# A change to a kernel

A Trainium2 kernel in Tile for eight cores. Each change is traced through the code before it is run; then its result is given, and at the end why.

## The inputs

From the reference program:

~~~python
kernel_name = 'mk_flamingo_gated_d1_seqx_r8_e5e71d'
~~~

The reference program's inputs, by name, type and shape, before any split over the cores:

~~~text
x: bfloat16 [32, 128, 128]
ctx_2048: bfloat16 [32, 128, 256]
mask_BxS2_fk1: bfloat16 [32, 128]
g_xattn: bfloat16 [1]
g_ffn: bfloat16 [1]
L0_xattn_W_src: bfloat16 [256, 256]
L0_xattn_b_src: bfloat16 [256]
L0_xattn_W_tgt: bfloat16 [128, 128]
L0_xattn_b_tgt: bfloat16 [128]
L0_xattn_W_out: bfloat16 [128, 256]
L0_xattn_b_out: bfloat16 [128]
L0_ffn_router_w: bfloat16 [8, 128]
L0_ffn_w1: bfloat16 [8, 128, 512]
L0_ffn_w2: bfloat16 [8, 512, 128]
~~~

## The kernel

This version passes the check below.

~~~python
import concourse.bass as bass
from concourse import mybir
BF = mybir.dt.bfloat16
F32 = mybir.dt.float32
AF = mybir.ActivationFunctionType
OP = mybir.AluOpType
AX = mybir.AxisListType
ALL = ("core_a", "core_b", "hbm")
NEG = -30000.0
def input_shard_spec():
    return {
        "x": (ALL, None, None),
        "ctx_2048": (ALL, None, None),
        "mask_BxS2_fk1": (ALL, None),
    }
def kernel(tc, ins, outs):
    nc = tc.nc
    out = outs[0][:, :, :]
    ins = {k: (v[:] if len(v.shape) == 1 else v[tuple(slice(None) for _ in v.shape)]) for k, v in ins.items()}
    NB = 4
    with (
        tc.sbuf_pool(name="const", bufs=1) as cp,
        tc.sbuf_pool(name="work", bufs=2) as wp,
        tc.psum_pool(name="ps", bufs=2) as pp,
    ):
        def sm(dt=F32):
            return pp.tile([128, 512 if dt == F32 else 1024], dt, name="sm", bufs=4)
        x_sb = cp.tile([128, NB, 128], BF, name="x_sb")
        nc.sync.dma_start(out=x_sb[:], in_=ins["x"].rearrange("b t d -> t b d"))
        ws_sb = cp.tile([128, 2, 256], BF, name="ws_sb")
        nc.scalar.dma_start(out=ws_sb[:], in_=ins["L0_xattn_W_src"].rearrange("(k o) f -> o k f", o=128))
        ctx_sb = cp.tile([128, NB, 256], BF, name="ctx_sb")
        nc.sync.dma_start(out=ctx_sb[:], in_=ins["ctx_2048"].rearrange("b s f -> s b f"))
        wt_sb = cp.tile([128, 128], BF, name="wt_sb")
        nc.scalar.dma_start(out=wt_sb[:], in_=ins["L0_xattn_W_tgt"])
        wo_sb = cp.tile([128, 256], BF, name="wo_sb")
        nc.scalar.dma_start(out=wo_sb[:], in_=ins["L0_xattn_W_out"])
        nc.scalar.preload_act_table_set("natural_log_exp_and_others")
        ident = cp.tile([128, 128], BF, name="ident")
        nc.vector.memset(ident[:], 0.0)
        nc.gpsimd.affine_select(
            out=ident[:], in_=ident[:], compare_op=OP.not_equal, fill=1.0, base=0,
            pattern=[[-1, 128]], channel_multiplier=1,
        )
        mrow = cp.tile([1, NB, 128], BF, name="mrow")
        nc.gpsimd.dma_start(out=mrow[:], in_=ins["mask_BxS2_fk1"].unsqueeze(0))
        bcol = cp.tile([128, 3], BF, name="bcol")
        nc.gpsimd.dma_start(out=bcol[:, 0:2], in_=ins["L0_xattn_b_src"].rearrange("(k p) -> p k", p=128))
        btc = cp.tile([128, 1], BF, name="btc")
        nc.gpsimd.dma_start(out=btc[:], in_=ins["L0_xattn_b_tgt"].unsqueeze(1))
        brow = cp.tile([1, 128], BF, name="brow")
        nc.gpsimd.dma_start(out=brow[:], in_=ins["L0_xattn_b_out"].unsqueeze(0))
        gcol = cp.tile([128, 2], BF, name="gcol")
        nc.gpsimd.dma_start(out=gcol[:, 0:1], in_=ins["g_xattn"].partition_broadcast(128))
        nc.gpsimd.dma_start(out=gcol[:, 1:2], in_=ins["g_ffn"].partition_broadcast(128))
        rw_sb = cp.tile([8, 128], BF, name="rw_sb")
        nc.gpsimd.dma_start(out=rw_sb[:], in_=ins["L0_ffn_router_w"])
        w1_sb = [cp.tile([128, 2, 512], BF, name=f"w1_{i}") for i in range(4)]
        w2_sb = [cp.tile([128, 2, 4, 128], BF, name=f"w2_{i}") for i in range(4)]
        for i in range(4):
            es = slice(2 * i, 2 * i + 2)
            nc.sync.dma_start(out=w1_sb[i][:], in_=ins["L0_ffn_w1"][es].rearrange("e d h -> d e h"))
            nc.sync.dma_start(out=w2_sb[i][:], in_=ins["L0_ffn_w2"][es].rearrange("e (p c) d -> p e c d", c=4))
        ones = cp.tile([128, 128], BF, name="ones")
        nc.vector.memset(ones[:], 1.0)
        epsc = cp.tile([128, 1], F32, name="epsc")
        nc.vector.memset(epsc[:], 1e-5)
        hmf = cp.tile([128, 8, 128], BF, name="hmf")
        V = cp.tile([128, NB, 8, 17], BF, name="V")
        selr = cp.tile([8, 8, 128], BF, name="selr")
        def stats(src, mv):
            st = wp.tile([128, 6], F32, name="st", bufs=4)
            nc.vector.bn_stats(st[:], src)
            nc.vector.bn_aggr(mv, st[:])
        def rstd(mv, n, name):
            ln = wp.tile([128, n], F32, name="ln" + name)
            nc.scalar.activation(ln[:], mv[:, :, 1], AF.Ln, bias=epsc[:])
            rs = wp.tile([128, n], F32, name="rs" + name)
            nc.scalar.activation(rs[:], ln[:], AF.Exp, scale=-0.5)
            return rs
        mv1 = cp.tile([128, NB, 2], F32, name="mv1")
        for b in range(NB):
            stats(x_sb[:, b, :], mv1[:, b, :])
        rs1 = rstd(mv1, NB, "1")
        xn = cp.tile([128, NB, 128], BF, name="xn")
        for b in range(NB):
            nc.vector.tensor_scalar(
                xn[:, b, :], x_sb[:, b, :], mv1[:, b, 0:1], rs1[:, b:b + 1], op0=OP.subtract, op1=OP.mult
            )
        pw = sm(BF)
        for j in range(2):
            for k in range(2):
                o = (j * 2 + k) * 128
                nc.tensor.transpose(pw[:, o:o + 128], ws_sb[:, k, j * 128:(j + 1) * 128], ident[:])
        wsb = cp.tile([128, 512], BF, name="wsb")
        nc.scalar.copy(wsb[:], pw[:, 0:512])
        nc.tensor.transpose(pw[:, 512:640], wt_sb[:], ident[:])
        for j in range(2):
            nc.tensor.transpose(pw[:, 640 + j * 128:768 + j * 128], wo_sb[:, j * 128:(j + 1) * 128], ident[:])
        wtb = cp.tile([128, 384], BF, name="wtb")
        nc.vector.tensor_copy(wtb[:], pw[:, 512:896])
        def wsT(j, k):
            o = (j * 2 + k) * 128
            return wsb[:, o:o + 128]
        wtT = wtb[:, 0:128]
        woT = [wtb[:, 128:256], wtb[:, 256:384]]
        pc = sm(BF)
        cT = cp.tile([128, 2, NB, 128], BF, name="cT")
        for j in range(2):
            for b in range(NB):
                o = (j * 4 + b) * 128
                nc.tensor.transpose(pc[:, o:o + 128], ctx_sb[:, b, j * 128:(j + 1) * 128], ident[:])
        for j in range(2):
            nc.scalar.copy(cT[:, j].rearrange("p b s -> p (b s)"), pc[:, j * 512:(j + 1) * 512])
        bcf = cp.tile([128, 2], F32, name="bcf")
        nc.vector.tensor_copy(bcf[:, 0:1], bcol[:, 0:1])
        nc.vector.tensor_copy(bcf[:, 1:2], btc[:])
        pk = sm()
        for j in range(2):
            nc.tensor.matmul(pk[:], wsT(j, 0), cT[:, j].rearrange("p b s -> p (b s)"), start=(j == 0), stop=(j == 1))
        KT = cp.tile([128, NB, 128], BF, name="KT")
        nc.scalar.activation(KT[:].rearrange("p b s -> p (b s)"), pk[:], AF.Identity, bias=bcf[:, 0:1])
        pm = sm()
        for b in range(NB):
            nc.tensor.matmul(pm[:, b:b + 1], mrow[:, b, :], ones[0:1, 0:1], start=True, stop=True)
        mbias = cp.tile([128, NB], F32, name="mbias")
        nc.vector.tensor_scalar(mbias[:], pm[:, 0:NB], 0.0, NEG, op0=OP.is_equal, op1=OP.mult)
        pm2 = sm()
        nc.tensor.matmul(pm2[:], ones[0:1, :], mrow[:].rearrange("p b s -> p (b s)"), start=True, stop=True)
        tmb = cp.tile([128, NB * 128], BF, name="tmb")
        nc.scalar.copy(tmb[:], pm2[:])
        mbrow = cp.tile([1, NB, 128], BF, name="mbrow")
        nc.vector.tensor_scalar(mbrow[:], mrow[:], 0.0, NEG, op0=OP.is_equal, op1=OP.mult)
        nc.gpsimd.memset(hmf[:], 0.25)
        nc.gpsimd.affine_select(
            out=hmf[:], in_=hmf[:], compare_op=OP.is_ge, fill=0.0, base=0,
            pattern=[[-16, 8], [0, 128]], channel_multiplier=1,
        )
        nc.gpsimd.affine_select(
            out=hmf[:], in_=hmf[:], compare_op=OP.is_ge, fill=0.0, base=15,
            pattern=[[16, 8], [0, 128]], channel_multiplier=-1,
        )
        nc.gpsimd.memset(selr[:], 1.0)
        nc.gpsimd.affine_select(
            out=selr[:], in_=selr[:], compare_op=OP.is_equal, fill=0.0, base=0,
            pattern=[[-1, 8], [0, 128]], channel_multiplier=1,
        )
        nc.gpsimd.memset(V[:, :, :, 16], 1.0)
        xnT = cp.tile([128, NB, 128], BF, name="xnT")
        px = sm(BF)
        for b in range(NB):
            nc.tensor.transpose(px[:, b * 128:(b + 1) * 128], xn[:, b, :], ident[:])
        nc.vector.tensor_copy(xnT[:].rearrange("p b t -> p (b t)"), px[:, 0:512])
        pq = sm()
        nc.tensor.matmul(pq[:], wtT, xnT[:].rearrange("p b t -> p (b t)"), start=True, stop=True)
        QT = cp.tile([128, NB, 128], BF, name="QT")
        for g in range(2):
            gs = slice(g * 256, g * 256 + 256)
            nc.vector.scalar_tensor_tensor(
                QT[:, 2 * g:2 * g + 2, :].rearrange("p b t -> p (b t)"), pq[:, gs], bcf[:, 1:2], tmb[:, gs],
                op0=OP.add, op1=OP.mult,
            )
        pv = sm()
        for b in range(NB):
            for j in range(2):
                nc.tensor.matmul(
                    pv[:, b * 128:(b + 1) * 128], cT[:, j, b, :], wsT(j, 1), start=(j == 0), stop=(j == 1)
                )
        nc.scalar.copy(V[:, :, :, 0:16], pv[:].rearrange("p (b h d) -> p b h d", b=NB, h=8))
        gt = cp.tile([128, 2], F32, name="gt")
        nc.scalar.activation(gt[:], gcol[:], AF.Exp, scale=2.0)
        nc.vector.tensor_scalar_add(gt[:], gt[:], 1.0)
        nc.vector.reciprocal(gt[:], gt[:])
        nc.vector.tensor_scalar(gt[:], gt[:], -2.0, 1.0, op0=OP.mult, op1=OP.add)
        pr = sm()
        nc.tensor.matmul(pr[0:1, 0:128], bcol[:, 1:2], woT[1], start=True, stop=True)
        crow = cp.tile([1, 128], BF, name="crow")
        nc.vector.tensor_tensor(crow[:], pr[0:1, 0:128], brow[:], op=OP.add)
        x2nT = cp.tile([128, NB, 128], BF, name="x2nT")
        acc = cp.tile([128, NB, 128], F32, name="acc")
        cw = cp.tile([128, NB, 8], F32, name="cw")
        qes, nmTs = {}, {}
        def scores_max(b):
            qe = wp.tile([128, 8, 128], BF, name="qe", bufs=4)
            qes[b] = qe
            nc.vector.tensor_tensor(
                qe[:], QT[:, b, :].unsqueeze(1).broadcast_to([128, 8, 128]), hmf[:], op=OP.mult
            )
            S = pp.tile([128, 8, 128], F32, name="big", bufs=2)
            for g in range(2):
                nc.tensor.matmul(
                    S[:, g * 4:g * 4 + 4, :], ones[0:1, :],
                    mbrow[:, b, :].unsqueeze(1).broadcast_to([1, 4, 128]), start=True, stop=False,
                )
                for h in range(g * 4, g * 4 + 4):
                    nc.tensor.matmul(S[:, h, :], qe[:, h, :], KT[:, b, :], start=False, stop=(h % 4 == 3))
            nm = wp.tile([128, 8], BF, name="nm")
            nc.vector.tensor_reduce(nm[:], S[:], axis=AX.X, op=OP.max, negate=True)
            pn = sm(BF)
            nc.tensor.transpose(pn[0:8, 0:128], nm[:], ident[:])
            nmT = wp.tile([8, 128], BF, name="nmT", bufs=4)
            nmTs[b] = nmT
            nc.scalar.copy(nmT[:], pn[0:8, 0:128])
        def probs_u(b, pu):
            qe, nmT = qes[b], nmTs[b]
            ST = pp.tile([128, 8, 128], F32, name="big", bufs=2)
            for g in range(2):
                gs = slice(g * 4, g * 4 + 4)
                nc.tensor.matmul(ST[:, gs, :], KT[:, b, :], qe[:, gs, :], start=True, stop=False)
                for h in range(g * 4, g * 4 + 4):
                    nc.tensor.matmul(ST[:, h, :], selr[:, h, :], nmT[:], start=False, stop=(h % 4 == 3))
            P = wp.tile([128, 8, 128], BF, name="P", bufs=3)
            nc.scalar.activation(P[:], ST[:], AF.Exp, bias=mbias[:, b:b + 1])
            o = (b % 2) * 136
            for h in range(8):
                nc.tensor.matmul(
                    pu[:, o + h * 17:o + h * 17 + 17], P[:, h, :], V[:, b, h, :], start=True, stop=True
                )
        def attn_tail(g, pu):
            u3 = pu[:, 0:272].rearrange("p (h d) -> p h d", d=17)
            rd = wp.tile([128, 16], F32, name="rd")
            nc.vector.reciprocal(rd[:], u3[:, :, 16])
            un = wp.tile([128, 16, 16], BF, name="un")
            nc.vector.tensor_tensor(
                un[:], u3[:, :, 0:16], rd[:].unsqueeze(2).broadcast_to([128, 16, 16]), op=OP.mult
            )
            pt = sm(BF)
            for i in range(2):
                nc.tensor.transpose(
                    pt[:, i * 128:(i + 1) * 128], un[:, 8 * i:8 * i + 8].rearrange("p h d -> p (h d)"), ident[:]
                )
            uT = wp.tile([128, 256], BF, name="uT")
            nc.scalar.copy(uT[:], pt[:, 0:256])
            pa = sm()
            for i in range(2):
                b = 2 * g + i
                r = slice(i * 128, i * 128 + 128)
                nc.tensor.matmul(pa[:, r], xnT[:, b, :], woT[0], start=True, stop=False)
                nc.tensor.matmul(pa[:, r], ones[0:1, :], crow[:], start=False, stop=False)
                nc.tensor.matmul(pa[:, r], uT[:, r], woT[1], start=False, stop=True)
            bs = slice(2 * g, 2 * g + 2)
            nc.vector.scalar_tensor_tensor(
                acc[:, bs, :].rearrange("p b d -> p (b d)"), pa[:, 0:256], gt[:, 0:1],
                x_sb[:, bs, :].rearrange("p b d -> p (b d)"), op0=OP.mult, op1=OP.add,
            )
            mv = wp.tile([128, 2, 2], F32, name="mv2")
            for i in range(2):
                stats(acc[:, 2 * g + i, :], mv[:, i, :])
            rs = rstd(mv, 2, "2")
            x2n = wp.tile([128, 2, 128], BF, name="x2n")
            for i in range(2):
                nc.vector.tensor_scalar(
                    x2n[:, i, :], acc[:, 2 * g + i, :], mv[:, i, 0:1], rs[:, i:i + 1], op0=OP.subtract, op1=OP.mult
                )
            pt2 = sm(BF)
            for i in range(2):
                nc.tensor.transpose(pt2[:, i * 128:(i + 1) * 128], x2n[:, i, :], ident[:])
            nc.vector.tensor_copy(x2nT[:, bs, :].rearrange("p b t -> p (b t)"), pt2[:, 0:256])
        rwT = cp.tile([128, 8], BF, name="rwT")
        def router(g):
            pl = sm()
            for i in range(2):
                nc.tensor.matmul(pl[:, i * 8:i * 8 + 8], x2nT[:, 2 * g + i, :], rwT[:], start=True, stop=True)
            lg = wp.tile([128, 2, 8], F32, name="lg")
            nc.vector.tensor_copy(lg[:].rearrange("p b e -> p (b e)"), pl[:, 0:16])
            m8 = wp.tile([128, 2, 8], F32, name="m8")
            dl = wp.tile([128, 2, 8], F32, name="dl")
            mr = wp.tile([128, 2, 8], F32, name="mr")
            for i in range(2):
                nc.vector.max(m8[:, i, :], lg[:, i, :])
            nc.vector.tensor_tensor(dl[:], lg[:], m8[:, :, 0:1].broadcast_to([128, 2, 8]), op=OP.subtract)
            th = wp.tile([128, 2, 8], F32, name="th")
            nc.scalar.activation(th[:], dl[:], AF.Tanh, scale=0.5)
            nc.vector.memset(m8[:, :, 2:8], 3.0e38)
            for i in range(2):
                nc.vector.match_replace(mr[:, i, :], m8[:, i, :], lg[:, i, :], -3.0e38)
            sel = wp.tile([128, 2, 8], F32, name="sel")
            nc.vector.tensor_tensor(sel[:], mr[:], lg[:], op=OP.not_equal)
            den = wp.tile([128, 2, 8], F32, name="den")
            nc.vector.tensor_scalar(den[:], th[:], -1.0, 1.0, op0=OP.mult, op1=OP.add)
            nc.vector.reciprocal(den[:], den[:])
            ex = wp.tile([128, 2, 8], F32, name="ex")
            nc.vector.scalar_tensor_tensor(ex[:], th[:], 1.0, den[:], op0=OP.add, op1=OP.mult)
            es = wp.tile([128, 2, 8], F32, name="es")
            nc.vector.tensor_tensor(es[:], ex[:], sel[:], op=OP.mult)
            s1 = wp.tile([128, 2, 2], F32, name="s1")
            nc.vector.tensor_reduce(s1[:, 0, :], ex[:], axis=AX.X, op=OP.add)
            nc.vector.tensor_reduce(s1[:, 1, :], es[:], axis=AX.X, op=OP.add)
            s2 = wp.tile([128, 2], F32, name="s2")
            nc.vector.scalar_tensor_tensor(s2[:], s1[:, 0, :], 1e-9, s1[:, 1, :], op0=OP.mult, op1=OP.add)
            nc.vector.reciprocal(s2[:], s2[:])
            nc.vector.scalar_tensor_tensor(
                cw[:, 2 * g:2 * g + 2, :], es[:], gt[:, 1:2], s2[:].unsqueeze(2).broadcast_to([128, 2, 8]),
                op0=OP.mult, op1=OP.mult,
            )
        every = [cp.tile([128, 8, 2, 128], BF, name=f"every{g}") for g in range(2)]
        mine = [cp.tile([128, 2, 128], BF, name=f"mine{g}") for g in range(2)]
        def ffn(g):
            bs = slice(2 * g, 2 * g + 2)
            for e in range(8):
                w1, w2 = w1_sb[e // 2], w2_sb[e // 2]
                hp = pp.tile([128, 4, 256], F32, name="big", bufs=2)
                for c in range(4):
                    nc.tensor.matmul(
                        hp[:, c, :], w1[:, e % 2, c::4], x2nT[:, bs, :].rearrange("p b t -> p (b t)"),
                        start=True, stop=True,
                    )
                hs = wp.tile([128, 4, 256], BF, name="hs", bufs=3)
                nc.scalar.activation(hs[:], hp[:], AF.Gelu)
                yp = sm()
                for i in range(2):
                    for c in range(4):
                        nc.tensor.matmul(
                            yp[:, i * 128:i * 128 + 128], hs[:, c, i * 128:i * 128 + 128], w2[:, e % 2, c, :],
                            start=(c == 0), stop=(c == 3),
                        )
                for i in range(2):
                    b = 2 * g + i
                    dst = mine[g][:, i, :] if e == 7 else acc[:, b, :]
                    nc.vector.scalar_tensor_tensor(
                        dst, yp[:, i * 128:i * 128 + 128], cw[:, b, e:e + 1], acc[:, b, :], op0=OP.mult, op1=OP.add
                    )
        out_v = out.rearrange("(r g b) t d -> g t r b d", g=2, b=2)
        def exchange(g):
            with tc.collective(replica_groups=[list(range(8))], shared_outs=[every[g][:]], sems=1) as cc:
                (recv,) = cc.sems
                inc = cc.remote_dma_broadcast_einops(
                    every[g][:].rearrange("p r b d -> p r (b d)"), mine[g][:].rearrange("p b d -> p (b d)"),
                    remote_sem=recv, repeat="R p f -> S p R f",
                )
                cc.wait_inc(recv, inc, acquire=[every[g][:]])
            for i in range(2):
                nc.sync.dma_start(out=out_v[g][:, :, i, :], in_=every[g][:, :, i, :])
        scores_max(0)
        scores_max(1)
        puA = sm()
        probs_u(0, puA)
        probs_u(1, puA)
        scores_max(2)
        scores_max(3)
        attn_tail(0, puA)
        prw = sm(BF)
        nc.tensor.transpose(prw[:, 0:8], rw_sb[:], ident[0:8, 0:8])
        nc.vector.tensor_copy(rwT[:], prw[:, 0:8])
        puB = sm()
        probs_u(2, puB)
        probs_u(3, puB)
        attn_tail(1, puB)
        router(0)
        router(1)
        ffn(0)
        exchange(0)
        ffn(1)
        exchange(1)
~~~

## The check

Each version is built for the chip and then run in the instruction-level simulator with its race detector on. The run must end, and the outputs must be finite and agree with the reference within bounds. A version can fail by a data race, a semaphore race, a deadlock, NaN or inf, wrong values, a read of memory that it has not written, or a refusal by the build. The simulator fills memory that was never written with NaN and refuses most reads of bytes that still belong to an earlier tile. Tile gives a tile its slot at its first write; tiles of one tag take their slots in the order in which the code first writes them, while other ready work may be reordered; a deadlock over slots is found when the kernel is built. The race detector takes semaphore waits and drains, with what follows from them, as order. Queue order serves between TensorE's matmuls and transposes, except in the row-tile case below; on another engine it does not order a compute instruction's write after an earlier compute instruction's read, whatever the distance. It also counts as data races, when nothing orders them, two engines on one PSUM bank and 32-partition quadrant, reads included; two matmuls from different row tiles of one tiling mode into one bank and quadrant; and two Pool instructions in which different Q7 cores both read or both write the same 16 partitions, the cores being counted from each operand's start partition. A wait on an engine's compute instruction covers its earlier compute instructions. Most reads of SBUF or PSUM bytes last written under another tensor's name are refused, padding included.

## Change 1, to the kernel above

~~~diff
--- before.py
+++ after.py
@@ -2,6 +2,7 @@
 from concourse import mybir
 BF = mybir.dt.bfloat16
 F32 = mybir.dt.float32
+I32 = mybir.dt.int32
 AF = mybir.ActivationFunctionType
 OP = mybir.AluOpType
 AX = mybir.AxisListType
@@ -36,53 +37,64 @@
         wo_sb = cp.tile([128, 256], BF, name="wo_sb")
         nc.scalar.dma_start(out=wo_sb[:], in_=ins["L0_xattn_W_out"])
         nc.scalar.preload_act_table_set("natural_log_exp_and_others")
+        rowsA = cp.tile([128, 128], BF, name="rowsA")
+        rowsB = cp.tile([128, 128], BF, name="rowsB")
         ident = cp.tile([128, 128], BF, name="ident")
-        nc.vector.memset(ident[:], 0.0)
+        nc.gpsimd.memset(ident[:], 0.0)
+        nc.vector.memset(rowsA[:], 0.0)
+        nc.vector.memset(rowsB[:], 0.0)
+        dum = cp.tile([128, 512], BF, name="dum")
+        nc.vector.memset(dum[:], 0.0)
         nc.gpsimd.affine_select(
             out=ident[:], in_=ident[:], compare_op=OP.not_equal, fill=1.0, base=0,
             pattern=[[-1, 128]], channel_multiplier=1,
         )
-        mrow = cp.tile([1, NB, 128], BF, name="mrow")
-        nc.gpsimd.dma_start(out=mrow[:], in_=ins["mask_BxS2_fk1"].unsqueeze(0))
-        bcol = cp.tile([128, 3], BF, name="bcol")
-        nc.gpsimd.dma_start(out=bcol[:, 0:2], in_=ins["L0_xattn_b_src"].rearrange("(k p) -> p k", p=128))
-        btc = cp.tile([128, 1], BF, name="btc")
-        nc.gpsimd.dma_start(out=btc[:], in_=ins["L0_xattn_b_tgt"].unsqueeze(1))
-        brow = cp.tile([1, 128], BF, name="brow")
-        nc.gpsimd.dma_start(out=brow[:], in_=ins["L0_xattn_b_out"].unsqueeze(0))
-        gcol = cp.tile([128, 2], BF, name="gcol")
-        nc.gpsimd.dma_start(out=gcol[:, 0:1], in_=ins["g_xattn"].partition_broadcast(128))
-        nc.gpsimd.dma_start(out=gcol[:, 1:2], in_=ins["g_ffn"].partition_broadcast(128))
-        rw_sb = cp.tile([8, 128], BF, name="rw_sb")
-        nc.gpsimd.dma_start(out=rw_sb[:], in_=ins["L0_ffn_router_w"])
+        nc.gpsimd.dma_start(out=rowsA[0:4, :], in_=ins["mask_BxS2_fk1"])
+        nc.gpsimd.dma_start(out=rowsA[4:6, :], in_=ins["L0_xattn_b_src"].rearrange("(k p) -> k p", p=128))
+        nc.gpsimd.dma_start(out=rowsA[6:7, :], in_=ins["L0_xattn_b_tgt"].unsqueeze(0))
+        hm8 = cp.tile([128, 8], BF, name="hm8")
+        nc.gpsimd.memset(hm8[:], 0.25)
+        nc.gpsimd.affine_select(
+            out=hm8[:], in_=hm8[:], compare_op=OP.is_ge, fill=0.0, base=0,
+            pattern=[[-16, 8]], channel_multiplier=1,
+        )
+        nc.gpsimd.affine_select(
+            out=hm8[:], in_=hm8[:], compare_op=OP.is_ge, fill=0.0, base=15,
+            pattern=[[16, 8]], channel_multiplier=-1,
+        )
+        nc.gpsimd.dma_start(out=rowsB[0:1, :], in_=ins["L0_xattn_b_out"].unsqueeze(0))
+        nc.gpsimd.dma_start(out=rowsB[1:9, :], in_=ins["L0_ffn_router_w"])
+        nc.gpsimd.dma_start(out=rowsB[9:10, 0:1], in_=ins["g_xattn"].unsqueeze(0))
+        nc.gpsimd.dma_start(out=rowsB[9:10, 1:2], in_=ins["g_ffn"].unsqueeze(0))
         w1_sb = [cp.tile([128, 2, 512], BF, name=f"w1_{i}") for i in range(4)]
         w2_sb = [cp.tile([128, 2, 4, 128], BF, name=f"w2_{i}") for i in range(4)]
         for i in range(4):
             es = slice(2 * i, 2 * i + 2)
             nc.sync.dma_start(out=w1_sb[i][:], in_=ins["L0_ffn_w1"][es].rearrange("e d h -> d e h"))
             nc.sync.dma_start(out=w2_sb[i][:], in_=ins["L0_ffn_w2"][es].rearrange("e (p c) d -> p e c d", c=4))
+        pd = sm()
+        for i in range(8):
+            nc.tensor.matmul(pd[:], dum[:, 0:128], dum[:], start=True, stop=True)
+        epsc = cp.tile([128, 1], F32, name="epsc")
+        nc.vector.memset(epsc[:], 1e-5)
         ones = cp.tile([128, 128], BF, name="ones")
         nc.vector.memset(ones[:], 1.0)
-        epsc = cp.tile([128, 1], F32, name="epsc")
-        nc.vector.memset(epsc[:], 1e-5)
         hmf = cp.tile([128, 8, 128], BF, name="hmf")
+        nc.scalar.copy(hmf[:], hm8[:].unsqueeze(2).broadcast_to([128, 8, 128]))
         V = cp.tile([128, NB, 8, 17], BF, name="V")
-        selr = cp.tile([8, 8, 128], BF, name="selr")
+        nc.gpsimd.memset(V[:, :, :, 16], 1.0)
         def stats(src, mv):
             st = wp.tile([128, 6], F32, name="st", bufs=4)
             nc.vector.bn_stats(st[:], src)
             nc.vector.bn_aggr(mv, st[:])
-        def rstd(mv, n, name):
-            ln = wp.tile([128, n], F32, name="ln" + name)
-            nc.scalar.activation(ln[:], mv[:, :, 1], AF.Ln, bias=epsc[:])
-            rs = wp.tile([128, n], F32, name="rs" + name)
-            nc.scalar.activation(rs[:], ln[:], AF.Exp, scale=-0.5)
-            return rs
         mv1 = cp.tile([128, NB, 2], F32, name="mv1")
+        ln1 = cp.tile([128, NB], F32, name="ln1")
+        rs1 = cp.tile([128, NB], F32, name="rs1")
+        xn = cp.tile([128, NB, 128], BF, name="xn")
         for b in range(NB):
             stats(x_sb[:, b, :], mv1[:, b, :])
-        rs1 = rstd(mv1, NB, "1")
-        xn = cp.tile([128, NB, 128], BF, name="xn")
+        nc.scalar.activation(ln1[:], mv1[:, :, 1], AF.Ln, bias=epsc[:])
+        nc.scalar.activation(rs1[:], ln1[:], AF.Exp, scale=-0.5)
         for b in range(NB):
             nc.vector.tensor_scalar(
                 xn[:, b, :], x_sb[:, b, :], mv1[:, b, 0:1], rs1[:, b:b + 1], op0=OP.subtract, op1=OP.mult
@@ -94,16 +106,9 @@
                 nc.tensor.transpose(pw[:, o:o + 128], ws_sb[:, k, j * 128:(j + 1) * 128], ident[:])
         wsb = cp.tile([128, 512], BF, name="wsb")
         nc.scalar.copy(wsb[:], pw[:, 0:512])
-        nc.tensor.transpose(pw[:, 512:640], wt_sb[:], ident[:])
-        for j in range(2):
-            nc.tensor.transpose(pw[:, 640 + j * 128:768 + j * 128], wo_sb[:, j * 128:(j + 1) * 128], ident[:])
-        wtb = cp.tile([128, 384], BF, name="wtb")
-        nc.vector.tensor_copy(wtb[:], pw[:, 512:896])
         def wsT(j, k):
             o = (j * 2 + k) * 128
             return wsb[:, o:o + 128]
-        wtT = wtb[:, 0:128]
-        woT = [wtb[:, 128:256], wtb[:, 256:384]]
         pc = sm(BF)
         cT = cp.tile([128, 2, NB, 128], BF, name="cT")
         for j in range(2):
@@ -112,40 +117,32 @@
                 nc.tensor.transpose(pc[:, o:o + 128], ctx_sb[:, b, j * 128:(j + 1) * 128], ident[:])
         for j in range(2):
             nc.scalar.copy(cT[:, j].rearrange("p b s -> p (b s)"), pc[:, j * 512:(j + 1) * 512])
-        bcf = cp.tile([128, 2], F32, name="bcf")
-        nc.vector.tensor_copy(bcf[:, 0:1], bcol[:, 0:1])
-        nc.vector.tensor_copy(bcf[:, 1:2], btc[:])
+        nc.tensor.transpose(pw[:, 512:640], wt_sb[:], ident[:])
+        for j in range(2):
+            nc.tensor.transpose(pw[:, 640 + j * 128:768 + j * 128], wo_sb[:, j * 128:(j + 1) * 128], ident[:])
+        wtb = cp.tile([128, 384], BF, name="wtb")
+        nc.scalar.copy(wtb[:], pw[:, 512:896])
+        wtT = wtb[:, 0:128]
+        woT = [wtb[:, 128:256], wtb[:, 256:384]]
+        pcol = sm(BF)
+        nc.tensor.transpose(pcol[:, 0:128], rowsA[:], ident[:])
+        colA = cp.tile([128, 8], F32, name="colA")
+        nc.vector.tensor_copy(colA[:, 0:7], pcol[:, 0:7])
+        pm = sm()
+        for b in range(NB):
+            nc.tensor.matmul(
+                pm[:, b * 128:(b + 1) * 128], ident[:, b:b + 1].broadcast_to([128, 128]), rowsA[:],
+                start=True, stop=True,
+            )
+        tmb = cp.tile([128, NB * 128], BF, name="tmb")
+        nc.scalar.copy(tmb[:], pm[:])
+        mbias = cp.tile([128, NB], F32, name="mbias")
+        nc.vector.tensor_scalar(mbias[:], colA[:, 0:4], 0.0, NEG, op0=OP.is_equal, op1=OP.mult)
         pk = sm()
         for j in range(2):
             nc.tensor.matmul(pk[:], wsT(j, 0), cT[:, j].rearrange("p b s -> p (b s)"), start=(j == 0), stop=(j == 1))
         KT = cp.tile([128, NB, 128], BF, name="KT")
-        nc.scalar.activation(KT[:].rearrange("p b s -> p (b s)"), pk[:], AF.Identity, bias=bcf[:, 0:1])
-        pm = sm()
-        for b in range(NB):
-            nc.tensor.matmul(pm[:, b:b + 1], mrow[:, b, :], ones[0:1, 0:1], start=True, stop=True)
-        mbias = cp.tile([128, NB], F32, name="mbias")
-        nc.vector.tensor_scalar(mbias[:], pm[:, 0:NB], 0.0, NEG, op0=OP.is_equal, op1=OP.mult)
-        pm2 = sm()
-        nc.tensor.matmul(pm2[:], ones[0:1, :], mrow[:].rearrange("p b s -> p (b s)"), start=True, stop=True)
-        tmb = cp.tile([128, NB * 128], BF, name="tmb")
-        nc.scalar.copy(tmb[:], pm2[:])
-        mbrow = cp.tile([1, NB, 128], BF, name="mbrow")
-        nc.vector.tensor_scalar(mbrow[:], mrow[:], 0.0, NEG, op0=OP.is_equal, op1=OP.mult)
-        nc.gpsimd.memset(hmf[:], 0.25)
-        nc.gpsimd.affine_select(
-            out=hmf[:], in_=hmf[:], compare_op=OP.is_ge, fill=0.0, base=0,
-            pattern=[[-16, 8], [0, 128]], channel_multiplier=1,
-        )
-        nc.gpsimd.affine_select(
-            out=hmf[:], in_=hmf[:], compare_op=OP.is_ge, fill=0.0, base=15,
-            pattern=[[16, 8], [0, 128]], channel_multiplier=-1,
-        )
-        nc.gpsimd.memset(selr[:], 1.0)
-        nc.gpsimd.affine_select(
-            out=selr[:], in_=selr[:], compare_op=OP.is_equal, fill=0.0, base=0,
-            pattern=[[-1, 8], [0, 128]], channel_multiplier=1,
-        )
-        nc.gpsimd.memset(V[:, :, :, 16], 1.0)
+        nc.scalar.activation(KT[:].rearrange("p b s -> p (b s)"), pk[:], AF.Identity, bias=colA[:, 4:5])
         xnT = cp.tile([128, NB, 128], BF, name="xnT")
         px = sm(BF)
         for b in range(NB):
@@ -154,12 +151,21 @@
         pq = sm()
         nc.tensor.matmul(pq[:], wtT, xnT[:].rearrange("p b t -> p (b t)"), start=True, stop=True)
         QT = cp.tile([128, NB, 128], BF, name="QT")
-        for g in range(2):
-            gs = slice(g * 256, g * 256 + 256)
+        def q_evac(b, n):
+            gs = slice(b * 128, (b + n) * 128)
             nc.vector.scalar_tensor_tensor(
-                QT[:, 2 * g:2 * g + 2, :].rearrange("p b t -> p (b t)"), pq[:, gs], bcf[:, 1:2], tmb[:, gs],
+                QT[:, b:b + n, :].rearrange("p b t -> p (b t)"), pq[:, gs], colA[:, 6:7], tmb[:, gs],
                 op0=OP.add, op1=OP.mult,
             )
+        qe = [cp.tile([128, 8, 128], BF, name=f"qe{b}") for b in range(NB)]
+        def q_expand(b):
+            nc.vector.tensor_tensor(
+                qe[b][:], QT[:, b, :].unsqueeze(1).broadcast_to([128, 8, 128]), hmf[:], op=OP.mult
+            )
+        q_evac(0, 1)
+        q_expand(0)
+        q_evac(1, 3)
+        q_expand(1)
         pv = sm()
         for b in range(NB):
             for j in range(2):
@@ -167,48 +173,33 @@
                     pv[:, b * 128:(b + 1) * 128], cT[:, j, b, :], wsT(j, 1), start=(j == 0), stop=(j == 1)
                 )
         nc.scalar.copy(V[:, :, :, 0:16], pv[:].rearrange("p (b h d) -> p b h d", b=NB, h=8))
-        gt = cp.tile([128, 2], F32, name="gt")
-        nc.scalar.activation(gt[:], gcol[:], AF.Exp, scale=2.0)
-        nc.vector.tensor_scalar_add(gt[:], gt[:], 1.0)
-        nc.vector.reciprocal(gt[:], gt[:])
-        nc.vector.tensor_scalar(gt[:], gt[:], -2.0, 1.0, op0=OP.mult, op1=OP.add)
-        pr = sm()
-        nc.tensor.matmul(pr[0:1, 0:128], bcol[:, 1:2], woT[1], start=True, stop=True)
-        crow = cp.tile([1, 128], BF, name="crow")
-        nc.vector.tensor_tensor(crow[:], pr[0:1, 0:128], brow[:], op=OP.add)
         x2nT = cp.tile([128, NB, 128], BF, name="x2nT")
         acc = cp.tile([128, NB, 128], F32, name="acc")
         cw = cp.tile([128, NB, 8], F32, name="cw")
-        qes, nmTs = {}, {}
-        def scores_max(b):
-            qe = wp.tile([128, 8, 128], BF, name="qe", bufs=4)
-            qes[b] = qe
-            nc.vector.tensor_tensor(
-                qe[:], QT[:, b, :].unsqueeze(1).broadcast_to([128, 8, 128]), hmf[:], op=OP.mult
-            )
-            S = pp.tile([128, 8, 128], F32, name="big", bufs=2)
-            for g in range(2):
-                nc.tensor.matmul(
-                    S[:, g * 4:g * 4 + 4, :], ones[0:1, :],
-                    mbrow[:, b, :].unsqueeze(1).broadcast_to([1, 4, 128]), start=True, stop=False,
-                )
-                for h in range(g * 4, g * 4 + 4):
-                    nc.tensor.matmul(S[:, h, :], qe[:, h, :], KT[:, b, :], start=False, stop=(h % 4 == 3))
-            nm = wp.tile([128, 8], BF, name="nm")
-            nc.vector.tensor_reduce(nm[:], S[:], axis=AX.X, op=OP.max, negate=True)
-            pn = sm(BF)
-            nc.tensor.transpose(pn[0:8, 0:128], nm[:], ident[:])
-            nmT = wp.tile([8, 128], BF, name="nmT", bufs=4)
-            nmTs[b] = nmT
-            nc.scalar.copy(nmT[:], pn[0:8, 0:128])
-        def probs_u(b, pu):
-            qe, nmT = qes[b], nmTs[b]
+        rwT = cp.tile([128, 8], BF, name="rwT")
+        gt = cp.tile([128, 2], F32, name="gt")
+        bad = cp.tile([128, 32], BF, name="bad")
+        unsafe = cp.tile([1, 1], I32, name="unsafe")
+        def small_b():
+            pb = sm(BF)
+            nc.tensor.transpose(pb[:, 0:128], rowsB[:], ident[:])
+            nc.vector.tensor_copy(rwT[:], pb[:, 1:9])
+            pg = sm()
+            nc.tensor.matmul(
+                pg[:, 0:2], ident[:, 9:10].broadcast_to([128, 128]), rowsB[:, 0:2], start=True, stop=True
+            )
+            nc.scalar.activation(gt[:], pg[:, 0:2], AF.Exp, scale=2.0)
+            nc.vector.tensor_scalar_add(gt[:], gt[:], 1.0)
+            nc.vector.reciprocal(gt[:], gt[:])
+            nc.vector.tensor_scalar(gt[:], gt[:], -2.0, 1.0, op0=OP.mult, op1=OP.add)
+        def probs_u(b, pu, nmT=None, selr=None):
             ST = pp.tile([128, 8, 128], F32, name="big", bufs=2)
             for g in range(2):
                 gs = slice(g * 4, g * 4 + 4)
-                nc.tensor.matmul(ST[:, gs, :], KT[:, b, :], qe[:, gs, :], start=True, stop=False)
-                for h in range(g * 4, g * 4 + 4):
-                    nc.tensor.matmul(ST[:, h, :], selr[:, h, :], nmT[:], start=False, stop=(h % 4 == 3))
+                nc.tensor.matmul(ST[:, gs, :], KT[:, b, :], qe[b][:, gs, :], start=True, stop=nmT is None)
+                if nmT is not None:
+                    for h in range(g * 4, g * 4 + 4):
+                        nc.tensor.matmul(ST[:, h, :], selr[:, h, :], nmT[:], start=False, stop=(h % 4 == 3))
             P = wp.tile([128, 8, 128], BF, name="P", bufs=3)
             nc.scalar.activation(P[:], ST[:], AF.Exp, bias=mbias[:, b:b + 1])
             o = (b % 2) * 136
@@ -216,7 +207,7 @@
                 nc.tensor.matmul(
                     pu[:, o + h * 17:o + h * 17 + 17], P[:, h, :], V[:, b, h, :], start=True, stop=True
                 )
-        def attn_tail(g, pu):
+        def attn_tail(g, pu, guard):
             u3 = pu[:, 0:272].rearrange("p (h d) -> p h d", d=17)
             rd = wp.tile([128, 16], F32, name="rd")
             nc.vector.reciprocal(rd[:], u3[:, :, 16])
@@ -230,13 +221,19 @@
                     pt[:, i * 128:(i + 1) * 128], un[:, 8 * i:8 * i + 8].rearrange("p h d -> p (h d)"), ident[:]
                 )
             uT = wp.tile([128, 256], BF, name="uT")
-            nc.scalar.copy(uT[:], pt[:, 0:256])
+            nc.vector.tensor_scalar_add(uT[:], pt[:, 0:256], colA[:, 5:6])
+            if guard:
+                cl = wp.tile([128, 16], F32, name="cl")
+                nc.vector.tensor_scalar(cl[:], u3[:, :, 16], 1e30, 1e-30, op0=OP.min, op1=OP.max)
+                nc.vector.tensor_tensor(bad[:, g * 16:g * 16 + 16], cl[:], u3[:, :, 16], op=OP.not_equal)
             pa = sm()
             for i in range(2):
                 b = 2 * g + i
                 r = slice(i * 128, i * 128 + 128)
                 nc.tensor.matmul(pa[:, r], xnT[:, b, :], woT[0], start=True, stop=False)
-                nc.tensor.matmul(pa[:, r], ones[0:1, :], crow[:], start=False, stop=False)
+                nc.tensor.matmul(
+                    pa[:, r], ident[:, 0:1].broadcast_to([128, 128]), rowsB[:], start=False, stop=False
+                )
                 nc.tensor.matmul(pa[:, r], uT[:, r], woT[1], start=False, stop=True)
             bs = slice(2 * g, 2 * g + 2)
             nc.vector.scalar_tensor_tensor(
@@ -246,7 +243,8 @@
             mv = wp.tile([128, 2, 2], F32, name="mv2")
             for i in range(2):
                 stats(acc[:, 2 * g + i, :], mv[:, i, :])
-            rs = rstd(mv, 2, "2")
+            rs = wp.tile([128, 2], F32, name="rs2")
+            nc.gpsimd.tensor_scalar(rs[:], mv[:, :, 1], 1e-5, -0.5, op0=OP.add, op1=OP.pow)
             x2n = wp.tile([128, 2, 128], BF, name="x2n")
             for i in range(2):
                 nc.vector.tensor_scalar(
@@ -256,7 +254,35 @@
             for i in range(2):
                 nc.tensor.transpose(pt2[:, i * 128:(i + 1) * 128], x2n[:, i, :], ident[:])
             nc.vector.tensor_copy(x2nT[:, bs, :].rearrange("p b t -> p (b t)"), pt2[:, 0:256])
-        rwT = cp.tile([128, 8], BF, name="rwT")
+        def safe_attention():
+            mb2 = wp.tile([128, 4 * 128], BF, name="mb2", bufs=1)
+            nc.vector.tensor_scalar(mb2[:], tmb[:], 0.0, NEG, op0=OP.is_equal, op1=OP.mult)
+            selr = wp.tile([128, 8, 128], BF, name="selr", bufs=1)
+            nc.gpsimd.memset(selr[:], 1.0)
+            nc.gpsimd.affine_select(
+                out=selr[:], in_=selr[:], compare_op=OP.is_equal, fill=0.0, base=0,
+                pattern=[[-1, 8], [0, 128]], channel_multiplier=1,
+            )
+            for g in range(2):
+                pu = sm()
+                for b in (2 * g, 2 * g + 1):
+                    S = pp.tile([128, 8, 128], F32, name="big", bufs=2)
+                    for h in range(8):
+                        nc.tensor.matmul(S[:, h, :], qe[b][:, h, :], KT[:, b, :], start=True, stop=True)
+                    Sm = wp.tile([128, 8, 128], F32, name="Sm", bufs=1)
+                    nc.vector.tensor_tensor(
+                        Sm[:], S[:],
+                        mb2[:, b * 128:(b + 1) * 128].unsqueeze(1).broadcast_to([128, 8, 128]), op=OP.add,
+                    )
+                    nm = wp.tile([128, 128], BF, name="nm", bufs=1)
+                    nc.vector.memset(nm[:], 0.0)
+                    nc.vector.tensor_reduce(nm[:, 0:8], Sm[:], axis=AX.X, op=OP.max, negate=True)
+                    pn = sm(BF)
+                    nc.tensor.transpose(pn[:, 0:128], nm[:], ident[:])
+                    nmT = wp.tile([128, 128], BF, name="nmT")
+                    nc.vector.tensor_copy(nmT[:], pn[:, 0:128])
+                    probs_u(b, pu, nmT, selr)
+                attn_tail(g, pu, False)
         def router(g):
             pl = sm()
             for i in range(2):
@@ -331,24 +357,29 @@
                 cc.wait_inc(recv, inc, acquire=[every[g][:]])
             for i in range(2):
                 nc.sync.dma_start(out=out_v[g][:, :, i, :], in_=every[g][:, :, i, :])
-        scores_max(0)
-        scores_max(1)
         puA = sm()
         probs_u(0, puA)
         probs_u(1, puA)
-        scores_max(2)
-        scores_max(3)
-        attn_tail(0, puA)
-        prw = sm(BF)
-        nc.tensor.transpose(prw[:, 0:8], rw_sb[:], ident[0:8, 0:8])
-        nc.vector.tensor_copy(rwT[:], prw[:, 0:8])
+        q_expand(2)
+        q_expand(3)
+        small_b()
+        attn_tail(0, puA, True)
         puB = sm()
         probs_u(2, puB)
         probs_u(3, puB)
-        attn_tail(1, puB)
+        attn_tail(1, puB, True)
+        pf = sm()
+        nc.tensor.matmul(pf[:, 0:32], ones[:], bad[:], start=True, stop=True)
+        nc.vector.tensor_reduce(unsafe[:], pf[0:1, 0:32], axis=AX.X, op=OP.add)
         router(0)
         router(1)
         ffn(0)
+        flag = nc.values_load(unsafe[0:1, 0:1], min_val=0, max_val=4096)
+        with tc.If(flag > 0):
+            safe_attention()
+            router(0)
+            router(1)
+            ffn(0)
         exchange(0)
         ffn(1)
         exchange(1)
~~~

### Trace

1. The diff, in order.
 - Adds `I32`, and `rowsA`, `rowsB`, `dum` (SBUF). `ident` is memset on Pool.
 - Small inputs go as rows into `rowsA[0:7]` and `rowsB[0:10]`. `hm8` replaces the `hmf` selects.
 - Adds `pd` (tag sm) with eight matmuls. `hmf` is a ScalarE copy.
 - `rstd` is inlined, and the wt/wo transposes move after `pc`.
 - `pcol`/`colA` replace `bcf`; `pm` makes `tmb`; `mbias` comes from `colA`.
 - `q_evac`/`q_expand` are added, with `qe` in the const pool.
 - `crow` and `scores_max` go; `small_b`, `bad` and `unsafe` are added.
 - `attn_tail` gets the guard, the `colA[:, 5:6]` bias and a Pool `pow`.
 - Adds `safe_attention`, `values_load` and `tc.If`.

2. Who writes `rowsA`/`rowsB` before the transposes? VectorE zeroes all 128 partitions. The DMAs fill `rowsA` rows 0-3 (mask), 4-5 (b_src), 6 (b_tgt); `rowsB` row 0 (b_out), 1-8 (router), 9 (gates, two columns). Each DMA overlaps the memset, so Tile adds the wait. Row 9 columns 2-127 and rows 10-127 hold zero, so no transpose meets NaN.

3. Do the indices agree? After the transpose, `colA[:, 0:4]` is the mask by key, 4 the K bias, 5 the V bias, 6 the target bias. Uses: `mbias` 0:4, `KT` 4:5, `uT` 5:6, `q_evac` 6:7. `colA[:, 7]` is unwritten and unread. `pb[:, 1:9]` is router_w transposed, [128, 8]. The gate selector `ident[:, 9:10]` picks row 9, so `pg[:, 0]` is g_xattn and `pg[:, 1]` is g_ffn, as `gt[:, 0:1]` and `gt[:, 1:2]` are used. The read of `pb` starts 2 bytes in; the Trainium skill's PSUM page says a bf16 read may start at any multiple of its element size.

4. Selector matmuls: lhsT[k, m] = ident[k, b] is 1 only at k = b, so out[m, n] = rowsA[b, n]. For b = 0, 1, 3 the columns are 0-127, 128-255, 384-511, within one 2 KiB bank. Each has `start=True`, which clears the bank's bits but not its data; nothing accumulates across blocks, so `tmb` is right. In `attn_tail`, `ident[:, 0:1]` adds row 0 (b_out) with `start=False` between the two other parts of the same group, all on TensorE in order.

5. The removed `crow` held b_out + b_v @ W_out. Is b_v now added once? `uT = pt + colA[:, 5:6]` has hd on partitions, and normalized probabilities sum to 1, so adding b_v after the division is the same algebra. `pa` then gets `uT` times `woT[1]` plus b_out. Matches.

6. `hm8[p, h]` keeps 0.25 where p - 16h >= 0 and 15 - p + 16h >= 0; h = 0 gives p 0-15, h = 7 gives 112-127. The broadcast copy yields the former `hmf`. The Pool steps all start at partition 0, so each core meets its own partitions only.

7. PSUM space: sm is 4 banks and big is 2 tiles of 2 banks, 8 in all. Slots in first-write order: pd, pw, pc, pcol, then pm takes pd's after its eight matmuls (no reader). pk can take pw's slot: does pw stay held by the late transposes? They are written before `pcol`, and `wtb` reads them on ScalarE with no dependence on pk. px and pq follow pc and pcol, whose readers need nothing later. The late reads of `pq` (`q_evac(1, 3)`) precede any need for that slot. No cycle.

8. `puA` is held through `probs_u`, `small_b` (pb, pg) and `attn_tail`. There pt, pa and pt2 rotate through the three other slots, and each is read before the next needs its slot. The guard reads `puA` before `pa` is consumed; `puB` follows. Free.

9. Does the unshifted exponent match? `ST` gets `start=True, stop=True` over 512 columns per bank. exp(S + mbias): a masked key gives exp(-30000) = 0, an unmasked one exp(S) of scaled scores. Dropping the row maximum cancels in the division. A query whose `tmb` is 0 gives S = 0, a sum equal to the number of open keys. Only a batch with every key masked would give 1/0; nothing printed shows such a mask, and the earlier code needed none.

10. Guard: `cl` clamps the sum between 1e-30 and 1e30, and `not_equal` against the PSUM original gives 0 or 1. It has one PSUM input and one SBUF input, within the VectorE rule of one PSUM tensor. `bad[:, 0:16]` and `bad[:, 16:32]` are both written before `pf`. `ones` is [128, 128] and written early. `pf[0]` holds counts of at most 128, so the sum is at most 4096, equal to `max_val`.

11. `tensor_reduce(unsafe[:], pf[0:1, 0:32], ..., op=OP.add)` writes int32 from fp32. Is it legal? The output lies in SBUF, four bytes, aligned; sums are exact below 2^24. A builder check on accumulation into a non-fp32 output is conceivable; the Trainium skill's int32 refusal concerns accumulator reads, another instruction. No printed line settles it, so it stays a risk.

12. Pool `tensor_scalar` with add and pow: `mv` and `rs` are SBUF, so the no-PSUM rule holds. Var + 1e-5 to the -0.5 is the earlier rstd. Pool support for `pow` is not stated by the skill; a smaller risk.

13. The `If` body. Tile schedules it as a unit and makes its semaphores. It reads `tmb`, `qe`, `KT`, `mbias`, all written before. `selr` rows 8-127 are zero, `nm` is memset before columns 0:8 are written, so `nmT` is finite. `pu` gets its slot after `pn` at the first `probs_u`; pn, pt, pa, pt2 leave room in four slots. `S` is read into `Sm` before the next big tile needs its slot. `Sm`, `selr` and `mb2` add about 7 KiB per partition; space is far off.

14. Is `acc` spoiled, since `ffn(0)` ran first? With the flag set, `attn_tail(g, pu, False)` rewrites `acc` wholly from `pa` and `x_sb`; router and ffn repeat, and `mine[0]` is rewritten before `exchange(0)`, which stays outside. With flag 0 the body is skipped, and `mine[0]` from the first `ffn(0)` is sent. The collective is on every core's path, so cores may differ in the branch.

15. Forecast: no ordering fault or wrong index was found. The riskiest new access is the flag: VectorE writes `unsafe`, engines load it for the branch; `unsafe[0:1, 0:1]` is a tile access that Tile orders. The remaining doubt is a refusal over the int32 add-reduce or the Pool `pow`, neither shown by a line. A pass is the likelier outcome.

Verdict before the run: it passes the check (chance of passing: 68 in 100).

### Result

The version was refused by the build.

~~~text
AssertionError: tensor_scalar on nc.gpsimd: op0=add and op1=pow must each be one of bypass, add, subtract, mult, max, min, is_equal, is_gt, is_ge, is_le, is_lt, the Pool engine's TENSOR_SCALAR op set (neuron-cc: NCC_IXCG966 "Instruction engine check failed (Pool)"; a bit-vector op pair is a Vector-engine-only form there, NCC_IBIR766). not_equal and the bit-vector ops run on nc.vector.tensor_scalar; divide, pow, mod and abs_max on neither engine's tensor_scalar
~~~

## Trying a fix

The message refuses a `tensor_scalar` on `nc.gpsimd` with `op0=add` and `op1=pow`. Only one line has that pair: `nc.gpsimd.tensor_scalar(rs[:], mv[:, :, 1], 1e-5, -0.5, op0=OP.add, op1=OP.pow)` in `attn_tail`, which the change put in place of `rstd(mv, 2, "2")`. Step 12 held it a smaller risk. `add` is in the listed Pool set and `pow` is not. The message also excludes `pow` from VectorE's `tensor_scalar`, so moving the line there cures nothing. A repair has to supply (variance + 1e-5) to the power -0.5 by legal instructions. ScalarE already does this for `rs1`: Ln with bias `epsc`, then Exp with scale -0.5. The same pair serves here, in both calls inside and outside the `If`. No other printed line uses `pow`.

~~~diff
--- before.py
+++ after.py
@@ -245,5 +245,7 @@
                 stats(acc[:, 2 * g + i, :], mv[:, i, :])
             rs = wp.tile([128, 2], F32, name="rs2")
-            nc.gpsimd.tensor_scalar(rs[:], mv[:, :, 1], 1e-5, -0.5, op0=OP.add, op1=OP.pow)
+            ln2 = wp.tile([128, 2], F32, name="ln2")
+            nc.scalar.activation(ln2[:], mv[:, :, 1], AF.Ln, bias=epsc[:])
+            nc.scalar.activation(rs[:], ln2[:], AF.Exp, scale=-0.5)
             x2n = wp.tile([128, 2, 128], BF, name="x2n")
             for i in range(2):
~~~

The refused instruction is gone, and Ln and Exp with these operands stood in the passing kernel. `ln2` holds 8 bytes of data per partition in each of two slots, and its one reader follows at once, so no slot cycle arises. The build stopped early, so a second fault may have been hidden: the int32 output of the add-reduce into `unsafe`, the load of the flag, or the tiles inside the `If`. These keep the chance well below certainty. Chance of passing: 66 in 100.

The patched version was refused by the build.

~~~text
ValueError: Not accumulating in float32! This might be a precision bug. Fix or silence `with nc.allow_low_precision(reason=...):`
~~~

### A second try, on top of the first

The first try's cause was right: the refusal over `pow` is gone and a fault it hid now shows. The message refuses an accumulation whose output is not float32. The line is `nc.vector.tensor_reduce(unsafe[:], pf[0:1, 0:32], axis=AX.X, op=OP.add)`: `unsafe` is an `I32` tile that the change added. The message names no line, but the other add-reduces write `s1`, an `F32` tile, and the `nm` reduce uses `max`. Step 11 left this check open. A repair can sum in float32, but has still to give `values_load` an integer, since `flag > 0` needs one. A float32 tile takes the sum, and a `tensor_copy` casts it into `unsafe`. The sum is a whole number of at most 32 x 128 = 4096, so the cast is exact. Silencing the check would step round it.

~~~diff
--- before.py
+++ after.py
@@ -373,5 +373,7 @@
         pf = sm()
         nc.tensor.matmul(pf[:, 0:32], ones[:], bad[:], start=True, stop=True)
-        nc.vector.tensor_reduce(unsafe[:], pf[0:1, 0:32], axis=AX.X, op=OP.add)
+        unsafe_f = cp.tile([1, 1], F32, name="unsafe_f")
+        nc.vector.tensor_reduce(unsafe_f[:], pf[0:1, 0:32], axis=AX.X, op=OP.add)
+        nc.vector.tensor_copy(unsafe[:], unsafe_f[:])
         router(0)
         router(1)
~~~

The only add-reduce with an integer output now writes float32, and the copy is a plain cast of a small whole number. The new tile holds 4 bytes of data in a partition, is written once and read once, and Tile orders the copy after the reduce and the flag's load after the copy. The build had not yet been shown to accept the load or the `If` body with its own PSUM tiles, so a further hidden refusal or slot deadlock remains possible. Chance of passing: 70 in 100.

The patched version passed the check.

The build accepts both patched lines, and the patched version passes; it was not run on a chip. Each patch cures its refusal for the check. The `If` body, hidden until now, builds too; no printed result says whether it was entered. Given up is one line of the change: the root in `attn_tail` goes back from Pool to ScalarE's Ln and Exp. The flag keeps its test, with one copy more. The sum is a small whole number, exact in float32 and in int32, so the second patch meets the build's dtype rule and does not mend a wrong value.

## Why change 1 failed

The first refusal rests on a rule that its message gives: both ops of a `tensor_scalar` on Pool must come from a fixed set. The build asserts when `attn_tail` is first traced. Before the change, `rstd` took the same root through ScalarE activations, and Pool did no arithmetic.

The second rule came to light only after the first refusal was cured: the build refuses an add-reduce whose output is not float32, unless low precision is allowed explicitly. An exact result does not exempt it. Before the change, every add-reduce wrote float32, and no integer flag existed.

On a chip. The build refuses this version, so no program exists and nothing reaches a chip.

The trace in hindsight. Step 12 stood at the right line and let it go. It checked the memory and the algebra, then ranked Pool support for `pow` as "a smaller risk". The change put a new ALU op on an engine whose compute instructions in the unchanged code are only memset and `affine_select`. No line of the kernel before the change used `pow` on any engine, while the removed `rstd` took the same power on ScalarE. That was ground to rank it as the leading risk.

Step 11 named the other fault too: "A builder check on accumulation into a non-fp32 output is conceivable". The second run bears this out. Its argument that sums are exact below 2^24 is true of the values but does not meet a check that goes by the output's dtype. Step 15 named both candidates, then called a pass likelier because no line showed either. Both were faults, so the forecast gave too little weight to two unproven forms that the change had introduced.

Step 9's "Only a batch with every key masked would give 1/0" is too strong: without the row maximum, a row whose open keys all have scores low enough for exp to underflow also sums to zero. The guard of step 10 flags both cases.

Step 13's "about 7 KiB" is right for the three tiles that it names: `selr` 2 KiB, `mb2` 1 KiB and `Sm` 4 KiB. `nm` at 256 bytes and two `nmT` slots of 256 bytes bring the total to 7.75 KiB.

To carry over. When a change puts arithmetic on an engine's `tensor_scalar`, check each of `op0` and `op1` against that engine's op set. An op such as `pow` that no line of the code before the change uses there is a leading refusal risk, even when its memory and its algebra are right. Check the output dtype of each add-reduce likewise: sum in float32 and cast afterwards, or allow low precision explicitly with a reason. One of the two is needed even where the integer sum would be exact.
